# A change to a kernel

A Trainium2 kernel in raw Bass. Each change is traced through the code before it is run; then its result is given, and at the end why.

## The inputs

From the reference program:

~~~python
kernel_name = 'mk_audio_tower_d1_tok_audfeat256_r4_620835'
~~~

The reference program's inputs, by name, type and shape:

~~~text
x: float32 [128, 64, 750]
L0_tok_w: float32 [1, 64]
L0_tok_b: float32 [1]
L0_attn_Q: float32 [8, 32, 64]
L0_attn_K: float32 [8, 32, 64]
L0_attn_VO: float32 [8, 64, 64]
L0_ffn_hl_w: float32 [4, 16, 64]
L0_ffn_hl_b: float32 [4, 16]
L0_ffn_wq: float32 [4, 4, 16, 16]
L0_ffn_wk: float32 [4, 16, 16]
L0_ffn_wv: float32 [4, 16, 16]
L0_ffn_gate_w: float32 [4, 4, 64]
L0_ffn_gate_b: float32 [4, 4]
L0_ffn_ln_g: float32 [16]
L0_ffn_ln_b: float32 [16]
L0_ffn_fc1_w: float32 [16, 16]
L0_ffn_fc1_b: float32 [16]
L0_ffn_fc2_w: float32 [16, 16]
L0_ffn_fc2_b: float32 [16]
L0_ffn_fnorm_g: float32 [16]
L0_ffn_fnorm_b: float32 [16]
L0_ffn_fgate_w: float32 [4, 64]
~~~

## The kernel

This version passes the check below. Parts that the changes do not touch are left out, as marked.

~~~python
from contextlib import ExitStack
import concourse.bass as bass
from concourse import mybir
F32 = mybir.dt.float32
BF16 = mybir.dt.bfloat16
ALU = mybir.AluOpType
ACT = mybir.ActivationFunctionType
AX = mybir.AxisListType
NBATCH, NFEAT, NTIME = 128, 64, 750
KW = 8
NTOK = -(-NTIME // KW)
TP = 96
HEADS, RANK = 8, 32
NH, NE, HD = 4, 4, 16
QB = 32
WIDTH = [QB, 2 * QB, NTOK]
START = [0, QB, 3 * QB]
SROW = START[2] + NTOK
# ... lines 19 to 21 left out
def positive(v):
    return not isinstance(v, int) or v > 0
def exists(m, total):
    return not isinstance(m, int) or 0 <= m < total
# ... lines 26 to 30 left out
def audio_tower(nc, x, tok_w, tok_b, attn_q, attn_k, attn_vo, hl_w, hl_b, wq, wk, wv, gate_w, gate_b,
                ln_g, ln_b, fc1_w, fc1_b, fc2_w, fc2_b, fnorm_g, fnorm_b, fgate_w, out):
    with ExitStack() as ctx:
        def sb(name, shape, dt=F32):
            return ctx.enter_context(nc.sbuf_tensor(name, shape, dt))
        def sem(name):
            return ctx.enter_context(nc.semaphore(name))
        psum = ctx.enter_context(nc.psum_tensor("psum", [128, 8, 512], F32))
        ident_w = sb("ident_w", [128, 128])
        ident = ident_w[:, :]
# ... lines 41 to 45 left out
        vo_w = sb("vo_w", [128, HEADS // 2, NFEAT])
# ... lines 47 to 86 left out
        def tok_S(G):
            return psum[:, G % 2, 0:128]
        def tok_P():
            return psum[:, 2, 0:TP]
        def x_bank(f):
            return psum[:, 3 + f, :]
        def x_out(Q):
            return psum[0:TP, 6 + Q % 2, 0:4 * NFEAT]
        V2 = 8
        V4 = 4
        NQUAD = NBATCH // 4
        HP = HEADS // 2
        NT = 3
# ... lines 100 to 106 left out
        xn = sb("xn", [TP, V4, 4, 2, NFEAT])
        xT = sb("xT", [128, 2, 4, TP])
        kp = sb("kp", [128, 2, 4, HP, TP])
        mx = sb("mx", [128, NT, 2, HP])
        pl = sb("pl", [128, NT, 2, HP])
        pr = sb("pr", [128, NT, 2, HP])
        pu = sb("pu", [128, NT, 2, HP, NTOK])
        pT = sb("pT", [NTOK, 2, 2, HP, NT, 4, TB])
        cT = sb("cT", [128, 4, HP, TP])
# ... lines 116 to 121 left out
        at_turned = sem("at_turned")
        at_xT = sem("at_xT")
        at_projected = sem("at_projected")
        at_q = sem("at_q")
        at_scored = sem("at_scored")
        at_maxed = sem("at_maxed")
        at_shifted = sem("at_shifted")
        at_exped = sem("at_exped")
        at_summed = sem("at_summed")
        at_inverted = sem("at_inverted")
        at_normed = sem("at_normed")
        at_pturned = sem("at_pturned")
        at_pT = sem("at_pT")
        at_mixed = sem("at_mixed")
        at_cT = sem("at_cT")
        at_out = sem("at_out")
        at_added = sem("at_added")
        g_made = sem("g_made")
        g_ready = sem("g_ready")
        at_Q = psum[:, 0, 0:4 * TP].rearrange("p (b t) -> p b t", b=4)
        def at_proj(half):
            return psum[:, 7 * half, 0:4 * TP].rearrange("p (b t) -> p b t", b=4)
        def at_bank(slot, par):
            return psum[:, 1 + 2 * slot + par, 0:HP * NTOK]
        def at_S(slot):
            return psum[:, 1 + 2 * slot:3 + 2 * slot, 0:HP * NTOK].rearrange("p a (h u) -> p a h u", h=HP)
        def at_P(ring):
            return psum[0:NTOK, 5 + ring, :]
# ... lines 150 to 156 stand in the diff
        wk_s = sb("wk_s", [HD, NH, HD])
        wvT = sb("wvT", [HD, NH, HD])
        m_s = sb("m_s", [HD, NH, NE, HD])
        aq = sb("aq", [NFEAT + 1, NE, NH, 32])
        wsx = sb("wsx", [NFEAT + 1, NH, 32])
        wtok = sb("wtok", [NFEAT + 1, 2, NH, HD])
        gT = sb("gT", [128, 2, NH * NE])
        gbb = sb("gbb", [TP, NH * NE])
        gam = sb("gam", [TP, 2, HD])
        bet = sb("bet", [TP, 2, HD])
        fc1 = sb("fc1", [NFEAT, 128])
        b1 = sb("b1", [NFEAT, 1])
        fc2 = sb("fc2", [NFEAT + 1, NFEAT])
        fgT = sb("fgT", [NFEAT, NH])
        causA = sb("causA", [QB, NE * QB], BF16)
        causB = sb("causB", [QB, NH, QB], BF16)
        l3_bn = sb("l3_bn", [TP, 4, 6])
        l3_mv = sb("l3_mv", [TP, 4, 2])
        l3_ve = sb("l3_ve", [TP, 4])
        l3_rs = sb("l3_rs", [TP, 4])
        x3T = sb("x3T", [NFEAT + 1, 4, TP])
# ... lines 178 to 197 left out
        sxd = sb("sxd", [128, 2, 4, NH, NTOK])
# ... lines 199 to 201 left out
        pu3 = sb("pu3", [128, 2, NH, NJ, NTOK])
# ... lines 203 to 211 left out
        pT3 = sb("pT3", [NTOK, NH, NE, NJ, QB])
# ... lines 213 to 221 left out
        S = {n: sem(n) for n in names3.split()}
# ... lines 223 to 229 left out
        F_ = psum[:, 0, :]
        def front_bank(g, e):
            return psum[:, (e + 1) % 4 if isinstance(g, int) and g == 0 else 0, 0:4 * TP]
        SJ = [psum[:, 2, NH * WIDTH[1]:NH * (WIDTH[1] + WIDTH[0])].rearrange("p (n u) -> p n u", n=NH),
              psum[:, 2, 0:NH * WIDTH[1]].rearrange("p (n u) -> p n u", n=NH),
              psum[:, 1, 0:NH * WIDTH[2]].rearrange("p (n u) -> p n u", n=NH)]
        CT = psum[:, 5, 0:NE * TP]
        C3 = psum[0:TP, 5, :].rearrange("p (e n c) -> p e n c", n=NH, c=32)
        R0, R1 = psum[:, 6, :], psum[:, 7, :]
        def P3(n):
            return psum[0:NTOK, 3 + n % 2, 0:NJ * 128]
# ... lines 241 to 243 left out
        def _(sp):
            def load(G):
                for p in range(GP):
                    slot = GP * (G % 2) + p
                    if positive(GQ * (G - 2) + p // 2 + 1):
# ... lines 249 to 254 left out
            for par in range(2):
                sp.dma_start(vo_w[64 * par:64 * par + 64, :, :],
                               attn_vo.rearrange("(hp par) d e -> par d hp e", par=2)[par]).then_inc(attn_loaded, 16)
# ... lines 258 to 260 left out
            for n in range(NH):
# ... lines 262 to 266 left out
                slow(b1[rows, :], fc1_b.rearrange("(i o) -> i o", o=1))
# ... lines 268 to 281 left out
            def store(g, g2, quad):
                sp.wait_ge(ho_made, g + 1)
                sp.dma_start(quad.rearrange("b t f -> t b f"),
                             ho[0:NTOK, g2, :].rearrange("t (b f) -> t b f", b=4)).then_inc(out_done[g2], 16)
# ... lines 286 to 291 left out
        def _(pool):
# ... lines 293 to 301 left out
            pool.affine_select(out=ident, in_=ident, compare_op=ALU.not_equal, fill=1.0,
                               base=0, pattern=[[-1, 128]], channel_multiplier=1).then_inc(pool_own, 1)
            for par in range(2):
                pool.memset(pick[:, par, 16 * par:16 * par + 16], 1.0).then_inc(picked, 1)
            pool.wait_ge(picked, 2)
            for par in range(2):
                k = pick[:, par, 16 * par:16 * par + 16]
# ... lines 309 to 311 left out
            for par in range(2):
                k = pick[:, par, 16 * par:16 * par + 16]
                pool.affine_select(out=k, in_=k, compare_op=ALU.is_ge, fill=0.0, base=KW - 1,
                                   pattern=[[KW, 16]], channel_multiplier=-1).then_inc(picked, 1)
            def ln_power(g):
                pool.wait_ge(ln_var, g + 1)
                if positive(g):
                    pool.wait_ge(ln_done, g)
                pool.tensor_tensor(ln_rs[:, 0:4], ln_ve[:, 0:4], neg_half[:, 0:4], ALU.pow).then_inc(ln_rstd, 1)
            def ln_apply(g, r):
                pool.wait_ge(ln_agg, g + 1)
                pool.tensor_tensor(xc[:, :, :], h[:, bass.ds(4 * g, 4), :], bcast(ln_mv[:, :, 0], 2, NFEAT),
                                   ALU.subtract).then_inc(ln_cent, 1)
                pool.wait_ge(ln_cent, g + 1)
                pool.wait_ge(ln_rstd, g + 1)
                if positive(4 * (g - V4)):
                    pool.wait_ge(at_mixed, 4 * (g - V4) + 4)
                elif not isinstance(g, int) or g == V4:
                    pool.wait_ge(at_mixed, 4)
                for a in range(2):
                    ins = pool.tensor_tensor(xn[:, r, :, a, :], xc[:, :, :], bcast(ln_rs[:, :], 2, NFEAT), ALU.mult)
                ins.then_inc(ln_done, 1)
            def norm_p(s, j):
                pool.wait_ge(at_inverted, s + 1)
                p = pu[:, j, :, :, :].rearrange("p a b u -> p (a b) u")
                pool.tensor_tensor(p, p, bcast(pr[:, j, :, :].rearrange("p a b -> p (a b)"), 2, NTOK),
                                   ALU.mult).then_inc(at_normed, 1)
            def attention(g, r):
                for j in range(NT):
# ... lines 341 to 349 stand in the diff
                ln_apply(g, g)
            pool.wait_ge(x_pooled, NQUAD)
            pool.memset(sxd[:, :, :, :, :], 0.0).then_inc(zeroed4, 1)
            pool.memset(pu3[:, :, :, :, :], 0.0).then_inc(zeroed4, 1)
            pool.memset(causA[:, :], 0.0).then_inc(causal_set, 1)
            pool.memset(causB[:, :, :], 0.0).then_inc(causal_set, 1)
            pool.wait_ge(causal_set, 2)
            cA = causA[:, :].rearrange("p (e t) -> p e t", e=NE)
            pool.affine_select(out=cA, in_=cA, compare_op=ALU.not_equal, fill=1.0, base=0,
                               pattern=[[0, NE], [-1, QB]], channel_multiplier=1).then_inc(causal_set, 1)
            pool.affine_select(out=causB[:, :, :], in_=causB[:, :, :], compare_op=ALU.is_ge, fill=MASKED, base=0,
                               pattern=[[0, NH], [-1, QB]], channel_multiplier=1).then_inc(causal_set, 1)
            pool.wait_ge(causal_set, 4)
            for r in range(V4):
                attention(r, r)
            with pool.Fori(1, NQUAD // V4 - 1) as q:
                for r in range(V4):
                    attention(V4 * q + r, r)
            def power3(g):
                pool.wait_ge(ln3_var, g + 1)
# ... lines 370 to 388 left out
            def norm_affine(g, g2, k, mul, mid, done, dst):
# ... lines 390 to 393 left out
                pool.tensor_tensor(dst[:, g2, :].rearrange("p (a d) -> p a d", d=HD), y, bcast(bet[:, k, :], 1, 16),
                                   ALU.add).then_inc(done, 1)
            def residual(g, g2):
                pool.wait_ge(t_made, g + 1)
                pool.tensor_tensor(ft[:, g2, :], ft[:, g2, :], fx[:, g2, :], ALU.add).then_inc(z_made, 1)
            def finish(g, g2, half):
# ... lines 400 to 406 left out
                if positive(half):
                    pool.wait_ge(out_done[g2], 16 * half)
                pool.tensor_tensor(ho[:, g2, :].rearrange("p (b f) -> p b f", b=4), fo[:, g2, :].rearrange("p (b f) -> p b f", b=4),
                                   h[:, bass.ds(4 * g, 4), :], ALU.add).then_inc(ho_made, 1)
            def experts(q):
                for v in range(V2):
                    m, g = V2 * q + v, 2 * q + v // 4
                    def rest(s):
                        G, g2 = 2 * q + (v - s) // 4, (v - s) // 4 % 2
                        if (v - s) % 4 or not exists(G, NQUAD):
# ... lines 417 to 437 left out
                    if exists(m - 2, NBATCH):
                        guard(m - 2, (v - 2) % V2, 2 * q + (v - 2) // 4)
                    if v % 4 == 3 and exists(g + 2, NQUAD):
# ... lines 441 to 443 left out
            for r in range(V4 - 1):
                attention(NQUAD - V4 + r, r)
            power3(0)
            power3(1)
            attention(NQUAD - 1, V4 - 1)
# ... lines 449 to 459 left out
        def _(pe):
            def turn(G, Q, f):
                n = GQ * G + Q
                if positive(n):
                    pe.wait_ge(x_scaled, 3 * (n - 1) + f + 1)
                for i in range(4):
                    pair, c = (f, i) if f < 2 else (i // 2, 4 + i % 2)
                    mm = pe.transpose(x_bank(f)[:, 128 * i:128 * i + 128],
                                      xs[:, GP * (G % 2) + 2 * Q + pair, 128 * c:128 * c + 128], ident)
# ... lines 469 to 472 left out
            def tok_score(G, p):
                pe.wait_ge(x_loaded[GP * (G % 2) + p], 16 * (G // 2) + 16)
                if p == 0 and positive(G - 1):
                    pe.wait_ge(tok_shifted, G - 1)
                for par in range(2):
                    i = 2 * p + par
                    for jj in range(3):
                        c = 2 * jj + par
# ... lines 481 to 485 left out
            def pool_x(n):
                pe.wait_ge(x_scaled, 3 * n + 3)
                if positive(n - 1):
                    pe.wait_ge(h_pooled, n - 1)
                for par in range(2):
                    for jj in range(3):
                        mm = pe.matmul(x_out(n)[32 * jj:32 * jj + 32, :], pick[:, par, :], xt[:, n % 2, :, 2 * jj + par, :, :],
                                       start=(par == 0), stop=(par == 1))
                mm.then_inc(x_pooled, 1)
            def tok_turn(G):
                pe.wait_ge(tok_normed, G + 1)
                if positive(G):
                    pe.wait_ge(tok_ready, G)
                pe.transpose(tok_P(), tok_e[:, :, :].rearrange("p w k -> p (w k)"), ident[0:TP, 0:TP]).then_inc(tok_turned, 1)
# ... lines 500 to 523 left out
            for half in range(2):
                for i in range(2):
                    for par in range(2):
                        hd = 2 * (2 * i + half) + par
                        mm = pe.matmul(psum[64 * half:64 * half + 64, 0, 64 * (2 * i + par):64 * (2 * i + par) + 64],
                                       k_w[:, hd, :], q_w[:, hd, :], start=True, stop=True)
            mm.then_inc(g_made, 1)
            pe.wait_ge(ff_loaded, FF_LOADS)
            for n in range(NH):
                for e in range(NE):
                    c = HD * (NE * n + e)
                    mm = pe.matmul(psum[0:HD, 1, c:c + HD], wq_s[:, n, e, :], wk_s[:, n, :], start=True, stop=True)
            mm.then_inc(w_made, 1)
            pe.wait_ge(w_read, 1)
            for n in range(NH):
                pe.matmul(psum[0:NFEAT + 1, 1, 64 * n:64 * n + 64], whl[:, n, :], m_s[:, n, :, :].rearrange("p e d -> p (e d)"),
                          start=True, stop=True)
                pe.matmul(psum[0:NFEAT + 1, 2, HD * n:HD * n + HD], whl[:, n, :], wvT[:, n, :], start=True, stop=True)
                mm = pe.matmul(psum[0:NFEAT + 1, 2, 64 + HD * n:64 + HD * n + HD], whl[:, n, :], ident[0:HD, 0:HD],
                               start=True, stop=True)
            mm.then_inc(w_made, 1)
            pe.wait_ge(w_read, 4)
            pe.wait_ge(g_ready, 1)
            def turn_x(g, r):
                pe.wait_ge(ln_done, g + 1)
                if positive(4 * g):
                    pe.wait_ge(at_q, 4 * g)
                for b in range(4):
                    mm = pe.transpose(at_Q[:, b, :], xn[:, r, b, :, :].rearrange("p a f -> p (a f)"), ident[0:TP, 0:TP])
                mm.then_inc(at_turned, 1)
            def project(g, r, i):
                if i == 0:
                    pe.wait_ge(at_xT, g + 1)
                else:
                    pe.wait_ge(at_q, 4 * g + 2)
                for half in range(2):
                    rows = slice(64 * half, 64 * half + 64)
                    mm = pe.matmul(at_proj(half), g_w[rows, i, :], xT[rows, r % 2, :, :], start=True, stop=True)
                mm.then_inc(at_projected, 1)
            def score_room(g, j):
                s = NT * g + j
                if j == 0:
                    pe.wait_ge(at_q, 4 * g + 4)
                if positive(s - 1):
                    pe.wait_ge(at_shifted, s - 1)
            def score(g, r, j):
                for b in range(4):
                    for par in range(2):
                        rows = slice(64 * par, 64 * par + 64)
                        mm = pe.matmul(at_bank((r + j) % 2, par)[TB * b:TB * b + TB, :],
# ... lines 574 to 606 stand in the diff
                                       start=(hp == 0), stop=(hp == HP - 1))
# ... lines 608 to 628 stand in the diff
                    project(g + 1, r1, 0)
                if now:
                    score(g, r, 1)
# ... lines 632 to 659 stand in the diff
            pe.wait_ge(h_pooled, NQUAD)
            for r in range(V4):
                attention(r, r)
            with pe.Fori(1, NQUAD // V4 - 1) as q:
                for r in range(V4):
                    attention(V4 * q + r, r)
            pe.wait_ge(causal_set, 4)
            def front_turn(g, g2):
                if positive(g):
                    pe.wait_ge(f_qc, 4 * g)
                pe.wait_ge(ln3_done, g + 1)
                pe.transpose(F_[:, 0:TP], xn3[:, 0:2, :].rearrange("p b f -> p (b f)"), ident[0:TP, 0:TP])
                for b in range(1, 4):
                    mm = pe.transpose(F_[0:NFEAT, TP * b:TP * b + TP], xn3[:, b, :], ident[0:TP, 0:TP])
                mm.then_inc(f_turned, 1)
            def front_sx(g, g2):
                pe.wait_ge(f_xT, g + 1)
                pe.matmul(F_[:, 0:4 * TP], wsx[:, :, :].rearrange("p n d -> p (n d)"),
                          x3T[:, :, :].rearrange("p b t -> p (b t)"), start=True, stop=True).then_inc(f_sx, 1)
            def front_tok(g, g2):
                pe.wait_ge(f_diag, g + 1)
                for b in range(4):
                    mm = pe.matmul(F_[0:TP, 128 * b:128 * b + 128], x3T[:, b, :], wtok[:, :, :, :].rearrange("p a n d -> p (a n d)"),
                                   start=True, stop=True)
                mm.then_inc(f_tok, 1)
            def front_q(g, g2, e):
                if isinstance(g, int) and g == 0:
                    if e == 3:
                        pe.wait_ge(f_va, 1)
                elif e == 0:
# ... lines 690 to 694 left out
            def score3(m, g, v):
# ... lines 696 to 698 left out
                if positive(m):
# ... lines 700 to 708 left out
            def turn_p3(m, v, n):
                if n == 0:
                    pe.wait_ge(s_exped, m + 1)
                if positive(4 * m + n - 1):
                    pe.wait_ge(p_copied, 4 * m + n - 1)
                for j in range(NJ):
                    mm = pe.transpose(P3(n)[:, 128 * j:128 * j + 128], pu3[:, v % 2, n, j, :], ident)
                mm.then_inc(p_turned, 1)
            def mix3(m, v):
                pe.wait_ge(p_copied, 4 * m + 4)
                if positive(m):
                    pe.wait_ge(c_normed, m)
                for n in range(NH):
                    mm = pe.matmul(CT[32 * n:32 * n + 32, :], va[0:NTOK, v // 4, v % 4, n, :],
                                   pT3[:, n, :, :, :].rearrange("p e j t -> p (e j t)"), start=True, stop=True)
                mm.then_inc(p_mixed, 1)
            def turn_c(m):
                pe.wait_ge(c_copied, m + 1)
                for e in range(NE):
                    mm = pe.transpose(C3[:, e, :, :].rearrange("p n c -> p (n c)"), ct3[:, e, :], ident)
                mm.then_inc(c_turned, 1)
            def gate_turn(g, g2, half):
                if half == 0:
                    pe.wait_ge(c_guarded, 4 * g + 4)
                    if positive(g):
# ... lines 734 to 736 left out
                for b in range(2):
                    o = o3[:, g2, 2 * half + b, :, :, :].rearrange("p n e d -> p (n e d)")
                    for hp in range(2):
                        mm = pe.transpose(R0[:, TP * (2 * b + hp):TP * (2 * b + hp + 1)], o[:, 128 * hp:128 * hp + 128],
                                          ident[0:TP, 0:TP])
                mm.then_inc(r0_turned, 1)
            def gate_logits(g, g2):
                pe.wait_ge(r0_copied, 2 * g + 2)
                for b in range(4):
                    for hp in range(2):
                        mm = pe.matmul(R0[0:TP, 16 * b:16 * b + 16], oT[:, b // 2, 2 * (b % 2) + hp, :], gT[:, hp, :],
                                       start=(hp == 0), stop=(hp == 1))
                mm.then_inc(r0_gated, 1)
            def turn_rest(g, g2, src, ready, done):
                pe.wait_ge(ready, g + 1)
                pe.transpose(R1[:, 0:TP], src[:, g2, 0:128], ident[0:TP, 0:TP])
                for b in range(1, 4):
                    mm = pe.transpose(R1[0:NFEAT, TP * b:TP * b + TP], src[:, g2, 64 * b:64 * b + 64], ident[0:TP, 0:TP])
# ... lines 755 to 770 left out
            def experts(q):
                for v in range(V2):
                    m, g, f2 = V2 * q + v, 2 * q + v // 4, (v // 4 + 1) % 2
                    more = exists(g + 1, NQUAD)
                    def rest(s, half=0):
                        G, g2 = 2 * q + (v - s) // 4, (v - s) // 4 % 2
                        if (v - s) % 4 or not exists(G, NQUAD):
                            return
                        if s == 6:
                            gate_turn(G, g2, half)
                        if s == 7:
                            gate_logits(G, g2)
                        if s == 13:
                            if positive(G - 1):
# ... lines 785 to 788 left out
                        if s == 19:
                            last = min(G + 2, NQUAD) if isinstance(G, int) else G + 2
# ... lines 791 to 794 left out
                    if exists(m - 1, NBATCH):
                        turn_p3(m - 1, (v - 1) % V2, 0)
                        turn_p3(m - 1, (v - 1) % V2, 1)
                    if v % 4 == 1 and more:
                        front_sx(g + 1, f2)
                    if exists(m, NBATCH):
                        score3(m, g, v)
                    if exists(m - 2, NBATCH):
# ... lines 803 to 808 left out
                    if exists(m - 1, NBATCH):
                        turn_p3(m - 1, (v - 1) % V2, 2)
                    if v % 4 == 2 and more:
                        front_q(g + 1, f2, 0)
                    if v % 4 == 3 and more:
# ... lines 814 to 816 left out
                    if v % 4 == 1 and exists(G13, NQUAD):
                        layer1(G13, (v - 13) // 4 % 2)
                    if exists(m - 1, NBATCH):
                        turn_p3(m - 1, (v - 1) % V2, 3)
                    if v % 4 == 0 and more:
                        front_turn(g + 1, f2)
                    if v % 4 == 1 and more:
                        front_tok(g + 1, f2)
                    rest(19)
                    if v % 4 == 2 and more:
                        front_q(g + 1, f2, 1)
                    if v % 4 == 3 and more:
                        front_q(g + 1, f2, 3)
                    if exists(m - 1, NBATCH):
                        mix3(m - 1, (v - 1) % V2)
            for r in range(V4):
                attention(NQUAD - V4 + r, r)
            pe.wait_ge(at_q, HP * NQUAD)
# ... lines 835 to 839 left out
            pe.wait_ge(at_shifted, NT * NQUAD)
            for e in range(NE):
                front_q(0, 0, e)
            pe.wait_ge(at_added, 2 * NQUAD)
# ... lines 844 to 852 left out
        def _(act):
# ... lines 854 to 856 left out
            def copy_tok(G):
                act.wait_ge(tok_turned, G + 1)
                if positive(GQ * G):
                    act.wait_ge(x_scaled, 3 * GQ * G)
                act.activation(tok_pT[:, :], tok_P(), ACT.Copy).then_inc(tok_ready, 1)
            def store_h(n):
                act.wait_ge(x_pooled, n + 1)
                act.activation(h[:, 4 * n:4 * n + 4, :].rearrange("p b f -> p (b f)"), x_out(n), ACT.Copy).then_inc(h_pooled, 1)
# ... lines 865 to 876 left out
            act.wait_ge(g_made, 1)
            act.activation(g_w[:, :, :].rearrange("p i c -> p (i c)"), psum[:, 0, 0:256], ACT.Copy,
                           scale=float(NFEAT) ** -0.5).then_inc(g_ready, 1)
            act.wait_ge(w_made, 1)
            act.activation(m_s[:, :, :, :].rearrange("p n e d -> p (n e d)"), psum[0:HD, 1, 0:256], ACT.Copy,
                           scale=float(HD) ** 0.5).then_inc(w_read, 1)
            act.wait_ge(w_made, 2)
            act.activation(aq[:, :, :, 0:HD].rearrange("p e n d -> p n e d"),
                           psum[0:NFEAT + 1, 1, 0:256].rearrange("p (n e d) -> p n e d", n=NH, e=NE), ACT.Copy).then_inc(w_read, 1)
            act.activation(wtok[:, :, :, :].rearrange("p a n d -> p (a n d)"), psum[0:NFEAT + 1, 2, 0:128], ACT.Copy).then_inc(w_read, 1)
            act.activation(wsx[:, :, 0:HD], psum[0:NFEAT + 1, 2, 64:128].rearrange("p (n d) -> p n d", n=NH), ACT.Copy).then_inc(w_read, 1)
            def copy_xT(g, r):
                act.wait_ge(at_turned, g + 1)
                act.activation(xT[:, r % 2, :, :].rearrange("p b t -> p (b t)"),
                               at_Q.rearrange("p b t -> p (b t)"), ACT.Copy).then_inc(at_xT, 1)
            def copy_k(g, r, i):
                act.wait_ge(at_projected, 2 * g + i + 1)
                for half in range(2):
                    act.activation(kp[:, r % 2, :, 2 * i + half, :], at_proj(half), ACT.Copy).then_inc(at_q, 1)
            def exp_s(s, j):
# ... lines 897 to 914 stand in the diff
                if before:
                    exp_s(s - 1, 2)
# ... lines 917 to 945 stand in the diff
            for r in range(V4):
                attention(r, r)
            with act.Fori(1, NQUAD // V4 - 1) as q:
                for r in range(V4):
                    attention(V4 * q + r, r)
            def front_xT(g):
                act.wait_ge(f_turned, g + 1)
                act.activation(x3T[0:NFEAT, :, :].rearrange("p b t -> p (b t)"), F_[0:NFEAT, 0:4 * TP], ACT.Copy).then_inc(f_xT, 1)
            def front_diag(g, g2):
                act.wait_ge(f_sx, g + 1)
                for n in range(NH):
                    rows = slice(32 * n, 32 * n + 32)
                    ins = act.activation(sxd[rows, g2, :, n, :], F_[rows, 0:4 * TP].rearrange("p (b t) -> p b t", b=4)[:, :, 0:NTOK],
                                         ACT.Copy)
                ins.then_inc(f_diag, 1)
            def front_q(g, g2, e):
                act.wait_ge(f_q, 4 * g + e + 1)
                act.activation(q3[:, g2, :, :, e, :], front_bank(g, e).rearrange("p (b j t) -> p b j t", b=4, j=NJ),
                               ACT.Copy).then_inc(f_qc, 1)
            def exp3(m, v):
# ... lines 966 to 970 left out
            def copy_p3(m, n):
                act.wait_ge(p_turned, 4 * m + n + 1)
                if n == 0 and positive(m):
                    act.wait_ge(p_mixed, m)
                act.activation(pT3[:, n, :, :, :].rearrange("p e j t -> p j e t"), P3(n).rearrange("p (j e t) -> p j e t", j=NJ, e=NE),
                               ACT.Copy).then_inc(p_copied, 1)
            def copy_ct(m):
                act.wait_ge(p_mixed, m + 1)
                act.activation(ct3[:, :, :].rearrange("p e t -> p (e t)"), CT, ACT.Copy).then_inc(c_copied, 1)
            def experts(q):
                for v in range(V2):
                    m, g, f2 = V2 * q + v, 2 * q + v // 4, (v // 4 + 1) % 2
                    more = exists(g + 1, NQUAD)
                    def rest(s, half=0):
                        G, g2 = 2 * q + (v - s) // 4, (v - s) // 4 % 2
                        if (v - s) % 4 or not exists(G, NQUAD):
                            return
                        if s == 6:
                            act.wait_ge(r0_turned, 2 * G + half + 1)
                            act.activation(oT[:, half, :, :].rearrange("p a t -> p (a t)"), R0[:, 0:4 * TP],
                                           ACT.Copy).then_inc(r0_copied, 1)
# ... lines 992 to 994 left out
                        if s == 13:
                            act.wait_ge(r1_fxt, G + 1)
                            act.activation(fxT[:, g2, :], R1[0:NFEAT, 0:4 * TP], ACT.Copy).then_inc(r1_fxc, 1)
                        if s == 19:
                            act.wait_ge(r1_fot, G + 1)
                            act.activation(foT[:, g2, :], R1[0:NFEAT, 0:4 * TP], ACT.Copy).then_inc(r1_foc, 1)
# ... lines 1001 to 1003 left out
                    if exists(m - 2, NBATCH):
                        copy_ct(m - 2)
                    if exists(m - 1, NBATCH):
                        copy_p3(m - 1, 0)
                        copy_p3(m - 1, 1)
                    if v % 4 == 1 and more:
# ... lines 1010 to 1012 left out
                    if exists(m - 1, NBATCH):
                        copy_p3(m - 1, 2)
                    if v % 4 == 2 and more:
                        front_q(g + 1, f2, 0)
                    if v % 4 == 3 and more:
# ... lines 1018 to 1020 left out
                    if v % 4 == 1 and exists(G13, NQUAD):
                        g2 = (v - 13) // 4 % 2
                        act.wait_ge(r1_fc1, G13 + 1)
                        act.activation(hx[:, g2, :], R1[0:NFEAT, 0:4 * TP], ACT.Relu, bias=b1[:, :]).then_inc(r1_hx, 1)
                    if exists(m - 1, NBATCH):
                        copy_p3(m - 1, 3)
                    if exists(m, NBATCH):
                        exp3(m, v)
                    if v % 4 == 0 and more:
                        front_xT(g + 1)
                    if v % 4 == 2 and more:
                        front_q(g + 1, f2, 1)
                    if v % 4 == 3 and more:
# ... lines 1034 to 1037 left out
            for r in range(V4):
                attention(NQUAD - V4 + r, r)
# ... lines 1040 to 1054 left out
        def _(dve):
            def soft_tok(G):
# ... lines 1057 to 1060 left out
                dve.tensor_scalar(tok_mb[:, :], tok_m[:, :], tokb[:, :], None, ALU.add).then_inc(tok_biased, 1)
                dve.wait_ge(tok_biased, G + 1)
                if positive(G):
                    dve.wait_ge(tok_turned, G)
                dve.scalar_tensor_tensor(out=tok_e[:, :, :], in0=s, scalar=tokb[:, :], in1=bcast(tok_mb[:, :], 2, KW),
                                         op0=ALU.add, op1=ALU.subtract).then_inc(tok_shifted, 1)
            def norm_tok(G):
                dve.wait_ge(tok_exped, G + 1)
                dve.tensor_reduce(tok_l[:, :], tok_e[:, :, :], AX.X, ALU.add).then_inc(tok_summed, 1)
# ... lines 1070 to 1073 left out
            def scale_x(G, Q, f):
# ... lines 1075 to 1081 left out
                if f == 0 and positive(n - 1):
# ... lines 1083 to 1113 left out
            def ln_stats(g, part):
                if part == 0:
                    for b in range(4):
                        ins = dve.bn_stats(ln_bn[:, b, :], h[:, bass.ds(4 * g + b, 1), :].rearrange("p o f -> p (o f)"))
                    ins.then_inc(ln_stat, 1)
                else:
                    dve.wait_ge(ln_stat, g + 1)
                    if positive(g):
                        dve.wait_ge(ln_done, g)
                    dve.memset(spot[:, :], 0.0)
                    for b in range(4):
                        ins = dve.bn_aggr(ln_mv[:, b, :], ln_bn[:, b, :])
                    ins.then_inc(ln_agg, 1)
                    dve.wait_ge(ln_agg, g + 1)
                    dve.tensor_scalar(ln_ve[:, 0:4], ln_mv[:, 0:4, 1], EPS_LN, None, ALU.add).then_inc(ln_var, 1)
            def shift(s, r, j):
                sc = at_S((r + j) % 2)
                dve.wait_ge(at_scored, s + 1)
                dve.tensor_reduce(mx[:, j, :, :], sc, AX.X, ALU.max).then_inc(at_maxed, 1)
                dve.wait_ge(at_maxed, s + 1)
                if positive(2 * (s - NT) + 2):
                    dve.wait_ge(at_pturned, 2 * (s - NT) + 2)
                dve.tensor_tensor(pu[:, j, :, :, :], sc, bcast(mx[:, j, :, :], 3, NTOK), ALU.subtract).then_inc(at_shifted, 1)
            def sums(s, j):
                dve.wait_ge(at_exped, s + 1)
                dve.tensor_reduce(pl[:, j, :, :], pu[:, j, :, :, :], AX.X, ALU.add).then_inc(at_summed, 1)
                dve.wait_ge(at_summed, s + 1)
                if positive(s - NT + 1):
                    dve.wait_ge(at_normed, s - NT + 1)
                dve.reciprocal(pr[:, j, :, :], pl[:, j, :, :]).then_inc(at_inverted, 1)
            def add_out(g, half):
                dve.wait_ge(at_out, 2 * g + half + 1)
                hm = h[:, bass.ds(4 * g + 2 * half, 2), :]
                dve.tensor_tensor(hm, at_O(half).rearrange("p (b f) -> p b f", b=2), hm, ALU.add).then_inc(at_added, 1)
            def attention(g, r):
                for j in range(NT):
                    s = NT * g + j
                    if exists(s, NT * NQUAD):
                        shift(s, r, j)
                    if exists(s - 1, NT * NQUAD):
# ... lines 1154 to 1166 stand in the diff
                for r in range(V4):
                    attention(V4 * q + r, r)
            dve.wait_ge(ff_loaded, FF_LOADS)
            def stats3(g):
                for b in range(4):
                    ins = dve.bn_stats(l3_bn[:, b, :], h[:, bass.ds(4 * g + b, 1), :].rearrange("p o f -> p (o f)"))
                ins.then_inc(ln3_stat, 1)
                dve.wait_ge(ln3_stat, g + 1)
                dve.memset(spot[:, :], 0.0)
                for b in range(4):
                    ins = dve.bn_aggr(l3_mv[:, b, :], l3_bn[:, b, :])
                ins.then_inc(ln3_agg, 1)
                dve.wait_ge(ln3_agg, g + 1)
                dve.tensor_scalar(l3_ve[:, 0:4], l3_mv[:, 0:4, 1], EPS_LN, None, ALU.add).then_inc(ln3_var, 1)
            def apply3(g):
                dve.wait_ge(ln3_rstd, g + 1)
                if positive(g):
                    dve.wait_ge(f_turned, g)
                for b in range(4):
                    ins = dve.tensor_scalar(xn3[:, b, :], h[:, bass.ds(4 * g + b, 1), :].rearrange("p o f -> p (o f)"),
                                            l3_mv[:, b, 0:1], l3_rs[:, b:b + 1], ALU.subtract, ALU.mult)
                ins.then_inc(ln3_done, 1)
            def front_va(g, g2):
                dve.wait_ge(f_tok, g + 1)
                if positive(4 * (g - 1)):
# ... lines 1192 to 1196 left out
                if isinstance(g, int) and g == 0:
# ... lines 1198 to 1203 left out
            def mix_experts(g, g2):
                dve.wait_ge(g_mul, g + 1)
                dve.tensor_reduce(yy[:, g2, :].rearrange("p (a d) -> p a d", d=HD),
                                  o3[:, g2, :, :, :, :].rearrange("p b n e d -> p (b n) d e"), AX.X, ALU.add).then_inc(g_sum, 1)
                dve.wait_ge(g_sum, g + 1)
                y = yy[:, g2, :].rearrange("p (b c) -> p b c", b=4)
                dve.tensor_tensor(y, y, bcast(resid[:, :, :].rearrange("p n d -> p (n d)"), 1, 4), ALU.add).then_inc(y_made, 1)
# ... lines 1211 to 1215 left out
            def shift3(m, v):
                dve.wait_ge(s_maxed, m + 1)
                if positive(4 * (m - 1)):
# ... lines 1219 to 1226 left out
            def norm3(m, v, g):
                dve.wait_ge(c_inv, m + 1)
                if positive(g - 1):
# ... lines 1230 to 1232 left out
            def centre(g, g2, k, src, made, summed, cent):
                dve.wait_ge(made, g + 1)
                y = src[:, g2, :].rearrange("p (a d) -> p a d", d=HD)
                dve.tensor_reduce(st[:, g2, k, 0, :], y, AX.X, ALU.add).then_inc(summed, 1)
                dve.wait_ge(summed, g + 1)
                dve.scalar_tensor_tensor(out=yc[:, g2, k, :].rearrange("p (a d) -> p a d", d=HD), in0=bcast(st[:, g2, k, 0, :], 2, HD),
                                         scalar=-1.0 / HD, in1=y, op0=ALU.mult, op1=ALU.add).then_inc(cent, 1)
            def variance(g, g2, k, sq, var, eps):
                dve.wait_ge(sq, g + 1)
                dve.tensor_reduce(st[:, g2, k, 1, :], ysq[:, g2, k, :].rearrange("p (a d) -> p a d", d=HD), AX.X, ALU.add).then_inc(var, 1)
                dve.wait_ge(var, g + 1)
                dve.tensor_scalar(st[:, g2, k, 2, :], st[:, g2, k, 1, :], 1.0 / HD, EPS_FF, ALU.mult, ALU.add).then_inc(eps, 1)
# ... lines 1245 to 1248 left out
            def gate_shift(g, g2):
                dve.wait_ge(r0_gated, g + 1)
                l = gl[:, g2, :].rearrange("p (b c) -> p b c", b=4)
                dve.tensor_tensor(l, R0[0:TP, 0:64].rearrange("p (b c) -> p b c", b=4), bcast(gbb[:, :], 1, 4), ALU.add).then_inc(g_added, 1)
# ... lines 1253 to 1257 left out
            def gate_sum(g, g2):
                dve.wait_ge(g_exped, g + 1)
                dve.tensor_reduce(gs[:, g2, :], ge[:, g2, :].rearrange("p (a e) -> p a e", e=NE), AX.X, ALU.add).then_inc(g_summed, 1)
# ... lines 1261 to 1277 left out
            def head_sum(g, g2):
                dve.wait_ge(fl_exped, g + 1)
                dve.tensor_reduce(fs[:, g2, :], fe[:, g2, :].rearrange("p (b n) -> p b n", b=4), AX.X, ALU.add).then_inc(fl_summed, 1)
                dve.wait_ge(fl_summed, g + 1)
                dve.reciprocal(fr[:, g2, :], fs[:, g2, :]).then_inc(fl_inv, 1)
            def experts(q):
                for v in range(V2):
                    m, g, f2 = V2 * q + v, 2 * q + v // 4, (v // 4 + 1) % 2
                    more = exists(g + 1, NQUAD)
                    def rest(s):
                        G, g2 = 2 * q + (v - s) // 4, (v - s) // 4 % 2
                        if (v - s) % 4 or not exists(G, NQUAD):
# ... lines 1290 to 1315 left out
                    if v % 4 == 0 and more:
                        apply3(g + 1)
                    if v % 4 == 2 and more:
                        front_va(g + 1, f2)
                    if exists(m, NBATCH):
                        maximum3(m, v)
                    if exists(m - 2, NBATCH):
                        invert3(m - 2, (v - 2) % V2)
                    if exists(m, NBATCH):
                        shift3(m, v)
                    if exists(m - 2, NBATCH):
                        norm3(m - 2, (v - 2) % V2, 2 * q + (v - 2) // 4)
                    if v % 4 == 3 and exists(g + 2, NQUAD):
# ... lines 1329 to 1331 left out
            for r in range(V4 - 1):
                attention(NQUAD - V4 + r, r)
            dve.wait_ge(at_added, 4)
# ... lines 1335 to 1337 left out
            attention(NQUAD - 1, V4 - 1)
            attention(NQUAD, 0)
            attention(NQUAD + 1, 1)
            dve.wait_ge(at_added, 2 * NQUAD)
# ... lines 1342 to 1354 left out
def kernel(**inputs):
# ... lines 1356 to 1364 left out
    args.append(nc.dram_tensor("out_h", (NBATCH, NTOK, NFEAT), F32, kind="ExternalOutput").ap())
# ... lines 1366 to 1368 left out
~~~

## The check

Each version is built for the chip and then run in the instruction-level simulator with its race detector on. The run must end, and the outputs must be finite and agree with the reference within bounds. A version can fail by a data race, a semaphore race, a deadlock, NaN or inf, wrong values, a read of memory that it has not written, or a refusal by the build. The simulator fills memory that was never written with NaN and refuses most reads of bytes that still belong to an earlier tile.

## Change 1, to the kernel above

~~~diff
--- before.py
+++ after.py
@@ -150,7 +150,7 @@
         def at_C(ring):
             return psum[:, 5 + ring, 0:HP * TP]
         def at_O(half):
-            return psum[0:TP, 6, 0:2 * NFEAT]
+            return psum[0:TP, 7 * half, 4 * TP:4 * TP + 2 * NFEAT]
         NJ = 3
         whl = sb("whl", [HD, NH, NFEAT + 1])
         wq_s = sb("wq_s", [HD, NH, NE, HD])
@@ -341,9 +341,9 @@
                     s = NT * g + j
                     if exists(s - 1, NT * NQUAD):
                         norm_p(s - 1, (j - 1) % NT)
+                    if j == 0 and exists(g + 2, NQUAD):
+                        ln_power(g + 2)
                     if j == 1 and exists(g + 2, NQUAD):
-                        ln_power(g + 2)
-                    if j == 2 and exists(g + 2, NQUAD):
                         ln_apply(g + 2, (r + 2) % V4)
             for g in range(2):
                 ln_power(g)
@@ -574,33 +574,36 @@
                                        xT[rows, r % 2, b, TB * j:TB * j + TB], kp[rows, r % 2, b, :, 0:NTOK],
                                        start=True, stop=True)
                 mm.then_inc(at_scored, 1)
-            def turn_p(s, j, par, ring):
+            def turn_p(g, j, par):
+                s = NT * g + j
                 pe.wait_ge(at_normed, s + 1)
-                room = 2 * s + par - (0 if (j, par) in ((1, 1), (2, 0)) else 1)
-                if positive(room):
-                    pe.wait_ge(at_pT, room)
+                if j == 1:
+                    if exists(g - 1, NQUAD):
+                        pe.wait_ge(at_cT, 4 * (g - 1) + 3 + par)
+                    else:
+                        pe.wait_ge(at_pT, 1 + par)
+                elif j == 2:
+                    pe.wait_ge(at_pT, 2 * s - 1 + par)
+                elif exists(g - 1, NQUAD):
+                    pe.wait_ge(at_cT, 4 * (g - 1) + 1 + par)
                 for hp in range(HP):
-                    mm = pe.transpose(at_P(ring)[:, 128 * hp:128 * hp + 128], pu[:, j, par, hp, :], ident)
+                    mm = pe.transpose(at_P(par)[:, 128 * hp:128 * hp + 128], pu[:, j, par, hp, :], ident)
                 mm.then_inc(at_pturned, 1)
-            def mix(g, r, b, ring):
-                if b == 0:
+            def mix(g, r, b):
+                if b < 2:
                     pe.wait_ge(at_pT, 2 * NT * g + 2 * NT)
-                elif b == 1 and exists(g + 1, NQUAD):
-                    pe.wait_ge(at_pT, 2 * NT * g + 2 * NT + 1)
-                elif b == 2:
-                    pe.wait_ge(at_cT, 4 * g + 2)
-                elif b == 3:
-                    pe.wait_ge(at_cT, 4 * g + 1)
-                    if exists(g + 1, NQUAD):
-                        pe.wait_ge(at_pT, 2 * NT * g + 2 * NT + 2)
+                elif exists(g + 1, NQUAD):
+                    pe.wait_ge(at_pT, 2 * NT * g + 2 * NT + b - 1)
+                else:
+                    pe.wait_ge(at_cT, 4 * g + b - 1)
                 for par in range(2):
-                    mm = pe.matmul(at_C(ring)[64 * par:64 * par + 64, :], xn[0:NTOK, r, b, 0, :],
+                    mm = pe.matmul(at_C(b % 2)[64 * par:64 * par + 64, :], xn[0:NTOK, r, b, 0, :],
                                    pT[:, r % 2, par, :, :, b, :], start=True, stop=True)
                 mm.then_inc(at_mixed, 1)
             def give_out(g, half):
                 pe.wait_ge(at_cT, 4 * g + 4)
-                if half == 1:
-                    pe.wait_ge(at_added, 2 * g + 1)
+                if exists(g - 1, NQUAD):
+                    pe.wait_ge(at_added, 2 * (g - 1) + 1 + half)
                 for b in (2 * half, 2 * half + 1):
                     for hp in range(HP):
                         mm = pe.matmul(at_O(half)[:, NFEAT * (b % 2):NFEAT * (b % 2) + NFEAT], cT[:, b, hp, :], vo_w[:, hp, :],
@@ -608,21 +611,18 @@
                 mm.then_inc(at_out, 1)
             def attention(g, r):
                 more, now, before, past = (exists(g + d, NQUAD) for d in (1, 0, -1, -2))
-                s, r1, b1 = NT * g, (r + 1) % V4, (r - 1) % V4
+                r1, b1 = (r + 1) % V4, (r - 1) % V4
                 if now:
                     score_room(g, 0)
                 if more:
                     turn_x(g + 1, r1)
                 if now:
                     score(g, r, 0)
-                if before:
-                    if past:
-                        pe.wait_ge(at_cT, 4 * (g - 2) + 3)
-                    turn_p(s - 2, 1, 0, 0)
                 if past:
                     give_out(g - 2, 0)
                 if before:
-                    turn_p(s - 2, 1, 1, 0)
+                    turn_p(g - 1, 1, 0)
+                    turn_p(g - 1, 1, 1)
                 if now:
                     score_room(g, 1)
                 if more:
@@ -632,28 +632,23 @@
                 if past:
                     give_out(g - 2, 1)
                 if before:
-                    turn_p(s - 1, 2, 0, 0)
+                    turn_p(g - 1, 2, 0)
+                    turn_p(g - 1, 2, 1)
+                if now:
+                    score_room(g, 2)
                 if more:
                     project(g + 1, r1, 1)
                 if now:
-                    score_room(g, 2)
+                    score(g, r, 2)
                 if before:
-                    if past:
-                        pe.wait_ge(at_added, 2 * (g - 2) + 2)
-                    turn_p(s - 1, 2, 1, 1)
+                    mix(g - 1, b1, 0)
+                    mix(g - 1, b1, 1)
                 if now:
-                    score(g, r, 2)
-                    turn_p(s, 0, 0, 0)
+                    turn_p(g, 0, 0)
+                    turn_p(g, 0, 1)
                 if before:
-                    mix(g - 1, b1, 0, 1)
-                    mix(g - 1, b1, 1, 0)
-                if now:
-                    if before:
-                        pe.wait_ge(at_cT, 4 * (g - 1) + 1)
-                    turn_p(s, 0, 1, 1)
-                if before:
-                    mix(g - 1, b1, 2, 0)
-                    mix(g - 1, b1, 3, 1)
+                    mix(g - 1, b1, 2)
+                    mix(g - 1, b1, 3)
             turn_x(0, 0)
             for i in range(2):
                 project(0, 0, i)
@@ -897,18 +892,18 @@
                 act.wait_ge(at_shifted, s + 1)
                 p = pu[:, j, :, :, :].rearrange("p a b u -> p (a b u)")
                 act.activation(p, p, ACT.Exp).then_inc(at_exped, 1)
-            def copy_pT(g, r, j, par, ring):
+            def copy_pT(g, r, j, par):
                 s = NT * g + j
                 act.wait_ge(at_pturned, 2 * s + par + 1)
                 if j == 0 and par == 0 and exists(g - 2, NQUAD):
                     act.wait_ge(at_mixed, 4 * (g - 2) + 4)
                 act.activation(pT[:, r % 2, par, :, j, :, :].rearrange("p h b t -> p h (b t)"),
-                               at_P(ring).rearrange("p (h c) -> p h c", h=HP), ACT.Copy).then_inc(at_pT, 1)
-            def copy_cT(g, b, ring):
+                               at_P(par).rearrange("p (h c) -> p h c", h=HP), ACT.Copy).then_inc(at_pT, 1)
+            def copy_cT(g, b):
                 act.wait_ge(at_mixed, 4 * g + b + 1)
                 if b == 0 and positive(2 * g):
                     act.wait_ge(at_out, 2 * g)
-                act.activation(cT[:, b, :, :].rearrange("p a t -> p (a t)"), at_C(ring), ACT.Copy).then_inc(at_cT, 1)
+                act.activation(cT[:, b, :, :].rearrange("p a t -> p (a t)"), at_C(b % 2), ACT.Copy).then_inc(at_cT, 1)
             def attention(g, r):
                 more, now, before = (exists(g + d, NQUAD) for d in (1, 0, -1))
                 s, r1, b1 = NT * g, (r + 1) % V4, (r - 1) % V4
@@ -917,29 +912,28 @@
                 if more:
                     copy_xT(g + 1, r1)
                 if before:
-                    copy_pT(g - 1, b1, 1, 0, 0)
-                    copy_pT(g - 1, b1, 1, 1, 0)
+                    copy_pT(g - 1, b1, 1, 0)
+                    copy_pT(g - 1, b1, 1, 1)
                 if more:
                     copy_k(g + 1, r1, 0)
                 if now:
                     exp_s(s, 0)
                 if before:
-                    copy_pT(g - 1, b1, 2, 0, 0)
+                    copy_pT(g - 1, b1, 2, 0)
+                    copy_pT(g - 1, b1, 2, 1)
                 if more:
                     copy_k(g + 1, r1, 1)
-                if before:
-                    copy_pT(g - 1, b1, 2, 1, 1)
                 if now:
                     exp_s(s + 1, 1)
-                    copy_pT(g, r, 0, 0, 0)
                 if before:
-                    copy_cT(g - 1, 0, 1)
-                    copy_cT(g - 1, 1, 0)
+                    copy_cT(g - 1, 0)
+                    copy_cT(g - 1, 1)
                 if now:
-                    copy_pT(g, r, 0, 1, 1)
+                    copy_pT(g, r, 0, 0)
+                    copy_pT(g, r, 0, 1)
                 if before:
-                    copy_cT(g - 1, 2, 0)
-                    copy_cT(g - 1, 3, 1)
+                    copy_cT(g - 1, 2)
+                    copy_cT(g - 1, 3)
             copy_xT(0, 0)
             for i in range(2):
                 copy_k(0, 0, i)
@@ -1154,13 +1148,16 @@
                         sums(s - 1, (j - 1) % NT)
                     if j < 2 and exists(g - 2, NQUAD):
                         add_out(g - 2, j)
-                    if j < 2 and exists(g + 2, NQUAD):
-                        ln_stats(g + 2, j)
+                    if j == 0 and exists(g + 2, NQUAD):
+                        ln_stats(g + 2, 1)
+                    if j == 2 and exists(g + 3, NQUAD):
+                        ln_stats(g + 3, 0)
             ln_stats(0, 0)
             ln_stats(0, 1)
             dve.wait_ge(h_pooled, NQUAD)
             ln_stats(1, 0)
             ln_stats(1, 1)
+            ln_stats(2, 0)
             for r in range(V4):
                 attention(r, r)
             with dve.Fori(1, NQUAD // V4 - 1) as q:
~~~

### Trace

1. The hunks in diff order:
   - `at_O(half)` moves from bank 6, columns 0:128, to banks 0 and 7, columns 384:512.
   - Pool: `ln_power(g + 2)` moves from j=1 to j=0, and `ln_apply` from j=2 to j=1 (`ln_rs`, `xc`, `xn`).
   - PE: `turn_p`, `mix` and `give_out` get new waits (`at_cT`, `at_pT`, `at_added`), with ring `par` or `b % 2` in banks 5 and 6.
   - PE `attention`: the order changes, and several bare `at_cT` and `at_added` waits go.
   - ACT: `copy_pT` and `copy_cT` use the same rings in a new order.
   - DVE: `ln_stats` part 1 for g+2 is at j=0, part 0 for g+3 is at j=2, and the prologue gains `ln_stats(2, 0)`.

2. Extent of the new `at_O`: 4*TP = 384 and 384+128 = 512, so it ends exactly at the 2 KiB bank end. `at_Q` and `at_proj` use columns 0:384, so bytes do not overlap inside the attention loop. The banks are nevertheless shared: bank 0 holds `at_Q`, `at_proj(0)` and `at_O(0)`, and bank 7 holds `at_proj(1)` and `at_O(1)`.

3. Layer-norm pipeline. Does part 0 always precede part 1? The prologue issues part 0 for quad 2, and attention(0) at j=0 does part 1 of quad 2. At j=2 it does part 0 of quad 3, which attention(1) finishes. In the loop q=1..6 the largest g is 27 and g+3 is 30. Attention(28) does part 0 of 31 and attention(29) part 1 of 31. `ln_bn` is not rewritten before the wait on `ln_agg` has passed. Part 1 waits `ln_done >= G` before it touches `ln_mv` and `ln_ve`, so the Pool reads of G-1 are over. Sound.

4. Pool `ln_apply(g + 2)` one step earlier: its wait is `at_mixed >= 4*(g-2)+4`. `mix(g-2, ..., 3)` is issued in PE attention(g-1), so the wait can be met, and it protects `xn` slot (g+2)%4. `ln_power(g+2)` needs `ln_var >= g+3`, given by DVE at j=0 after `sums(s-1)`, which does not need that Pool step. No cycle.

5. Ring of banks 5 and 6. The order per bank is P(g-1, j=1), P(g-1, j=2), C(g-1, b=par), P(g, j=0), C(g-1, b=2+par), P(g, j=1).
   - j=1, g=0: `at_pT >= 1+par` matches `copy_pT(0, j=0)`.
   - j=1, g=5: `at_cT >= 19+par` is quad 4, b=2+par, whose increments reach 4*4+3+par. Equal.
   - j=2, g=0, s=2: `at_pT >= 3+par`, the j=1 copies. Equal.
   - mix b<2: `at_pT >= 6g+6`, both j=2 copies done.
   - j=0, g=5: `at_cT >= 17+par`, the b=par copies of quad 4.
   - mix b=2,3: `at_pT >= 6g+6+b-1`, the j=0 copies of g+1.
   - mix(31, b=2,3): `at_cT >= 124+b-1`, the b=0,1 copies.

   Every removed wait has a counterpart here.

6. Is there a cycle between the engines in attention(5), s=15? `turn_p(4, 1, *)` needs `at_normed >= 14`, from Pool work of attention(4) at j=2. `score(5, 1)` waits `at_shifted >= 15`. `turn_p(4, 2, *)` needs `at_normed >= 15`, from `norm_p(14)`, fed by `sums(14)` after `shift(15)`, which needs `score(5, 0)` and `at_pturned >= 26`, given before it by `turn_p(4, 0, 1)`. `shift(16)` needs `at_pturned >= 28`, given by `turn_p(4, 1, 1)` before score 1. `shift(17)` needs `at_pturned >= 30`, given before score 2. `turn_p(5, 0, *)` needs `at_normed >= 16`, fed by `exp_s(15)` and `sums(15)`, both earlier. ACT issues the copies in PE's order: pT 1, pT 2, cT 0 and 1, pT 0, cT 2 and 3. No deadlock.

7. `give_out` against `at_O` bytes and `cT`. Give_out(g, half) waits `at_added >= 2*(g-1)+1+half`, the DVE read of the same half of the previous quad. Quads 0 need none, because `at_Q` work leaves those columns alone. `copy_cT(g-1, 0)` waits `at_out >= 2*(g-1)`, both halves of g-2. The accumulation over hp is consecutive on PE, so no other `start` in bank 0 falls inside a group. Values hold if banks never collide.

8. Banks 0 and 7 by bank rather than byte, attention(2). PE issues `turn_x(3, 3)` into bank 0 and increments `at_turned` to 4. ACT `copy_xT(3, 3)` waits `at_turned >= g + 1`, here 4, and reads `at_Q` in bank 0. PE goes on with `score(2, 2, 0)`, then `give_out(0, 0)`, which writes bank 0, partitions 0:96. Does a wait put this write after the ACT read?
   - `score_room(2, 0)` stands before `turn_x` and waits `at_q >= 12` and `at_shifted >= 5`; neither counts the copy of quad 3.
   - `give_out(0, 0)` waits `at_cT >= 4`, reached in attention(1), and has no `at_added` wait.
   - `at_xT >= 4` appears only in `project(3, 3, 0)`, which is later.

   Nothing orders the ACT read and the PE write in the same bank and quadrants.

9. The other direction: DVE `add_out(0, 0)` waits `at_out >= 1` and reads bank 0, columns 384:512. PE then runs `project(3, 3, 0)`, which writes bank 0 and waits `at_xT >= 4` and no `at_added`. ACT `copy_k(3, 3, 0)` also reads bank 0 while `add_out(0, 0)` may be reading it. The pairs recur every quad. In the old code `at_O` in bank 6 was fenced by `at_added` before the next tenant of bank 6.

10. Do disjoint columns excuse this? The Trainium skill's PSUM page says two different engines among TensorE, ScalarE and VectorE on one bank × quadrant collide even at disjoint columns, reads against reads included, and asks for ordering by bank. So the pairs are a real PSUM bank conflict, not merely neighbouring bytes.

11. The tail: `front_tok` writes `F_[0:TP, 384:512]`, the bytes of `at_O(0)`, and the printed `at_added >= 2 * NQUAD` wait comes after `front_q`. Lines 835 to 839 and 844 to 852 are left out, so this byte overlap stays undecided.

12. Weighing: rings, semaphore counts, the layer-norm shift and deadlock all close. What remains open is the sharing of banks 0 and 7 by PE, ACT and DVE with no ordering semaphore, met first around attention(2) with `give_out(0, 0)` against `copy_xT(3, 3)`. The forecast is a PSUM bank conflict reported as a data race; the remaining doubt is whether the detector compares banks or only bytes.

Verdict before the run: it fails with a data race (chance of passing: 23 in 100).

### Result

The version failed with a data race.

~~~text
PsumBankConflict: PSUM bank conflict (core 0): PE WRITE(psum) and the earlier Activation READ(psum) both use PSUM bank 0, partitions 0-31, and nothing orders them: the earlier instruction is Activation instruction #87 and engine PE is only synchronized with Activation instructions through #85.
Prior Instruction I-6672 : ACT Activation wait:S[at_turned]>=4 out=[dt.float32@xT_set+384:[[768, 128], [1, 384]]] in=[dt.float32@psum_set:[[4096, 128], [1, 384]], 0, 1, 0] func=ActivationFunctionType.Copy  update:S[at_xT]++1
Current Instruction I-2556 :  PE Matmult wait:S[at_cT]>=4 out=[dt.float32@psum_set+384:[[4096, 96], [1, 64]]] in=[dt.float32@vo_w_set:[[256, 128], [1, 64]], dt.float32@cT_set:[[1536, 128], [1, 96]]] start_tensor_calc=True stop_tensor_calc=False tile_size=(128, 128) tile_position=(0, 0) 
~~~

## Trying a fix

Steps 8 and 9: I-6672 is `copy_xT(3, 3)`, I-2556 `give_out(0, 0)`; PE is synchronized through Activation #85, not #87. Bank 0 likely also holds the tail's `F_`, so both halves go to bank 7, with `at_added` and `at_q` waits between tenants.

~~~diff
--- before.py
+++ after.py
@@ -151,5 +151,5 @@
             return psum[:, 5 + ring, 0:HP * TP]
         def at_O(half):
-            return psum[0:TP, 7 * half, 4 * TP:4 * TP + 2 * NFEAT]
+            return psum[0:TP, 7, 4 * TP:4 * TP + 2 * NFEAT]
         NJ = 3
         whl = sb("whl", [HD, NH, NFEAT + 1])
@@ -557,4 +557,6 @@
                 else:
                     pe.wait_ge(at_q, 4 * g + 2)
+                if exists(g - 3, NQUAD):
+                    pe.wait_ge(at_added, 2 * (g - 3) + 1 + i)
                 for half in range(2):
                     rows = slice(64 * half, 64 * half + 64)
@@ -603,6 +605,8 @@
             def give_out(g, half):
                 pe.wait_ge(at_cT, 4 * g + 4)
-                if exists(g - 1, NQUAD):
-                    pe.wait_ge(at_added, 2 * (g - 1) + 1 + half)
+                if positive(2 * g + half):
+                    pe.wait_ge(at_added, 2 * g + half)
+                if half == 1 and exists(g + 3, NQUAD):
+                    pe.wait_ge(at_q, 4 * (g + 3) + 2)
                 for b in (2 * half, 2 * half + 1):
                     for hp in range(HP):
~~~

Bank 7 now passes from `give_out` through `add_out` to `project`, and through `copy_k` back to `give_out`, each handover counted. The new risk is a deadlock, but each `add_out` needs only scores and turns that PE issues before the new wait. The left-out tail may use bank 7, or the first race may have hidden a second one; success is still the likelier end. Chance of passing: 83 in 100.

The patched version passed the check.

The run confirms the cure in the simulator; the patched version was not run on a chip. Both halves now share bank 7, so half 1 of `give_out` waits for `add_out` of half 0, as it did before the change. The forecast's "needs only scores and turns" is too narrow: `add_out` waits on `at_out` and follows `sums`, which needs `at_exped` and `at_normed`. The printed code places `F_` in bank 0 and `R1` in bank 7; only when the left-out lines of the tail use them, against `at_O`, was guessed.

## Why change 1 failed

The deciding rule, on the Trainium skill's PSUM page, goes by bank and 32-partition quadrant, not by column. That page measures a TensorE write against a ScalarE read as colliding at disjoint columns too, so if the two overlap in time on a chip, the run ends with an error and the read can return wrong data. Before the change `at_O` sat in bank 6, apart from `at_Q`, and `at_added` waits fenced it from that bank's next tenant.

The trace in hindsight. Step 8 decided it; step 10 supplied the bank rule. One sentence is too wide: step 5 ends with "Every removed wait has a counterpart here", but the two removed `at_added` waits, in `give_out` and before `turn_p(s - 1, 2, 1, 1)`, have none in its list. Step 7's remark that quad 0 needs no wait holds for bytes only, as step 8 shows for bank 0. The result settles the doubt in step 12: the detector compares banks, since the reported columns are disjoint.

Step 9's further pairs, `project` and `copy_k` against `add_out`, were not reported. In the patched version `project` waits on `at_added`, `copy_k` follows `project`, half 1 of `give_out` waits on `at_q`, and half 0 comes after the `at_q` wait in `score_room`, so the pairs in bank 7 are ordered; bank 0 no longer holds `at_O`. Step 11 rested on left-out lines and the result does not settle it; the patched version takes `at_O(0)` away from the bytes of `F_`. The failure left the deadlock argument of step 6 open. The patched version keeps the order of the instructions, adds waits and tightens others, and its run ended, which supports that argument.

To carry over. When a PSUM tile moves into the free columns of a bank already in use, list every PE, ACT and DVE access to that bank and find, for each pair of accesses by different engines that share a quadrant, a wait on the completion of the earlier one, direct or through a chain of waits, because disjoint columns do not separate them.
